# A change to a kernel

A Trainium2 kernel in raw Bass. Each change is traced through the code before it is run; then its result is given, and at the end why.

## The inputs

The reference program's inputs, by name, type and shape:

~~~text
L0_attn_hidden_states: float32 [8, 256, 128]
L0_attn_Wq: float32 [128, 128]
L0_attn_bq: float32 [128]
L0_attn_Wk: float32 [128, 128]
L0_attn_bk: float32 [128]
L0_attn_Wv: float32 [128, 128]
L0_attn_bv: float32 [128]
L0_attn_Wo: float32 [128, 128]
L0_attn_bo: float32 [128]
L0_attn_rel_k: float32 [41, 8]
L0_attn_rel_v: float32 [41, 8]
L0_ffn_gamma1: float32 [128]
L0_ffn_Wq: float32 [128, 128]
L0_ffn_bq: float32 [128]
L0_ffn_Wdown: float32 [128, 64]
L0_ffn_bdown: float32 [64]
L0_ffn_Wup: float32 [64, 256]
L0_ffn_bup: float32 [256]
L0_ffn_Wo: float32 [128, 128]
L0_ffn_bo: float32 [128]
L0_ffn_gamma2: float32 [128]
L0_ffn_Wg: float32 [128, 8]
L0_ffn_bg: float32 [8]
L0_ffn_We: float32 [8, 128, 128]
L1_attn_gamma: float32 [128]
L1_attn_w_q: float32 [128, 128]
L1_attn_w_kv: float32 [128, 256]
L1_attn_w_out: float32 [128, 128]
L1_ffn_gate_w: float32 [8, 128]
L1_ffn_gate_b: float32 [8]
L1_ffn_w1: float32 [8, 128, 176]
L1_ffn_b1: float32 [8, 176]
L1_ffn_w3: float32 [8, 128, 176]
L1_ffn_b3: float32 [8, 176]
L1_ffn_w2: float32 [8, 176, 128]
L1_ffn_b2: float32 [8, 128]
L1_ffn_sw1: float32 [128, 176]
L1_ffn_sb1: float32 [176]
L1_ffn_sw3: float32 [128, 176]
L1_ffn_sb3: float32 [176]
L1_ffn_sw2: float32 [176, 128]
L1_ffn_sb2: float32 [128]
~~~

## The kernel

This version passes the check below. Parts that the changes do not touch are left out, as marked.

~~~python
from contextlib import ExitStack
import concourse.bass as bass
from concourse import mybir
F32 = mybir.dt.float32
ALU = mybir.AluOpType
ACT = mybir.ActivationFunctionType
AX_X = mybir.AxisListType.X
P = 128
B = 8
S = 256
C = S // P
E = 128
H0, D0 = 16, 8
REL = 20
NREL = 2 * REL + 1
QI = P // H0
RT = S // QI
RTC = RT // C
PAIRS = RT // 2
L = 64
NE = 8
H1, D1 = 8, 16
# ... lines 23 to 27 left out
LN_EPS = 1e-5
RMS_EPS = 1e-6
# ... lines 30 to 35 stand in the diff
WEIGH = PAIR0 + STEPS_PER_PAIR * (PAIRS + 3)
PV_STEPS = 8
# ... lines 38 to 40 left out
def counted(name, n):
    return [(name, k) for k in range(n)]
def once(*names):
    return [(name, 0) for name in names]
EARLY = (once("norm1", "root1", "scale1", "turn1", "down", "up")
# ... lines 46 to 52 stand in the diff
    return {piece: first + n * (last + 1 - first) // len(pieces) for n, piece in enumerate(pieces)}
# ... lines 54 to 67 stand in the diff
    for name, n in cols:
        out[name] = (at, n)
        at += n
# ... lines 71 to 77 stand in the diff
            return ctx.enter_context(nc.sbuf_tensor(name, list(shape), F32))
        def sem(name, per):
            return ctx.enter_context(nc.semaphore(name)), per
        def view(t, off, dims, p0=0, np_=P):
            a = t[:]
            row = a.ap[0][0]
            return bass.AP(a.tensor, p0 * row + off, [[row, np_]] + [list(d) for d in dims])
        def wait(eng, signal, t, k):
            s, per = signal
            value = t * per + max(k, 0)
            if isinstance(value, int) and value <= 0:
                return
            eng.wait_ge(s, value)
        w = sb("w", P, W_N)
        r = sb("r", P, R_N)
        def wc(name, a=0, b=None, p0=0, p1=P):
            at, n = W_AT[name]
            return w[p0:p1, at + a:at + (n if b is None else b)]
        def rc(name):
            at, n = R_AT[name]
            return r[:, at:at + n]
        def rbc(name, copies):
# ... lines 100 to 126 stand in the diff
        rvm = sb("rvm", P, 512)
        w2 = sb("w2", P, RT, D0)
        relo = sb("relo", P, C, E)
        rden = sb("rden", P, C, H0)
        on = sb("on", P, C, E)
# ... lines 132 to 134 left out
        xl = sb("xl", P, C, E)
        hh = sb("hh", P, C, E)
# ... lines 137 to 143 stand in the diff
        lg = sb("lg", P, C, H0 * H0)
        lmx = sb("lmx", P, C, H0)
# ... lines 146 to 148 left out
        o3, o3T = at1, atT
        y = sb("y", P, C, E)
        ysq = sb("ysq", P, E)
        ss = sb("ss", P, C)
# ... lines 153 to 161 stand in the diff
        sc = sb("sc", P, C, NE)
        smx, ssum = sb("smx", P, C), sb("ssum", P, C)
        bi = sb("bi", P, C, NE)
        above, tied = sb("above", P, C, NE, NE), sb("tied", P, C, NE, NE)
        rank = sb("rank", P, C, NE)
        rw = sb("rw", P, C, NX)
# ... lines 168 to 173 stand in the diff
        b_s, b_t = bank[0:2], bank[2:4]
        b_rv, b_o = bank[4], bank[5]
# ... lines 176 to 188 stand in the diff
        rv_ps, rv_masked, rv_sum = sem("rv_ps", 4), sem("rv_masked", 4), sem("rv_sum", 4)
        w2_out, relo_in = sem("w2_out", 16), sem("relo_in", 16)
        o_ps, o_steps, on_ready = sem("o_ps", 1), sem("o_steps", 1), sem("on_ready", 1)
        onT_ps, onT_ready, wo_ps, x1_ready = sem("onT_ps", 1), sem("onT_ready", 1), sem("wo_ps", 1), sem("x1_ready", 1)
        ln_b, rstd_b, h_ready, hT_ps, hT_ready = sem("ln_b", 5), sem("rstd_b", 1), sem("h_ready", 1), sem("hT_ps", 1), sem("hT_ready", 1)
        qd_ps, dT_ready, q1_ready, kv_ps, kv_ready = sem("qd_ps", 1), sem("dT_ready", 1), sem("q1_ready", 1), sem("kv_ps", 1), sem("kv_ready", 1)
        xl_ready, res_b = sem("xl_ready", 1), sem("res_b", 1)
        qk_prod, qk_sum, l_max, l_sub, l_exp = sem("qk_prod", 2), sem("qk_sum", 2), sem("l_max", 1), sem("l_sub", 1), sem("l_exp", 1)
        l_sum, l_rec, pv_prod, pv_sum, at_ready = sem("l_sum", 1), sem("l_rec", 1), sem("pv_prod", 2), sem("pv_sum", 2), sem("at_ready", 1)
        atT_ps, atT_ready, fo_ps, y_ready = sem("atT_ps", 1), sem("atT_ready", 1), sem("fo_ps", 1), sem("y_ready", 1)
        y_sq, ss_eps, rstd_y, h2_ready = sem("y_sq", 2), sem("ss_eps", 1), sem("rstd_y", 1), sem("h2_ready", 1)
        h2T_ps, h2T_ready, g_ps = sem("h2T_ps", 1), sem("h2T_ready", 1), sem("g_ps", 1)
        g_steps, g_exp, gate_ready = sem("g_steps", 3), sem("g_exp", 1), sem("gate_ready", 3)
        we_ps, acc_e = sem("we_ps", 4), sem("acc_e", 2 * NE)
# ... lines 203 to 210 stand in the diff
        rwT_ps, rwT_ready = sem("rwT_ps", 1), sem("rwT_ready", 1)
        ab_ps, a_ready, u_ready, tanh_ready, hid_ready = sem("ab_ps", NCH), sem("a_ready", NCH), sem("u_ready", NCH), sem("tanh_ready", NCH), sem("hid_ready", NCH)
        eo_ps, eo_acc = sem("eo_ps", C * EG), sem("eo_acc", C * NX)
        stored = sem("stored", 16)
# ... lines 215 to 231 left out
        def _(sp):
# ... lines 233 to 246 stand in the diff
            def met(mark):
                if not isinstance(mark[1], int) or mark[1] > 0:
                    sp.wait_ge(*mark)
            def body(t):
# ... lines 251 to 253 left out
                if not isinstance(t, int) or t > 0:
                    xn_before, xres_before = due(xn_ready, t, 0), due(xres_ready, t, 0)
                    at = t * (S * E) if isinstance(t, int) else sp.snap(t * (S * E))
# ... lines 257 to 263 left out
                for qi in range(QI):
                    dst = view(qr, qi * H0, [[P, RT], [1, H0]], qi * D0, D0)
# ... lines 266 to 269 left out
                sp.dma_start(d_w2.rearrange("r q h d -> (q h) r d"), w2[:]).then_inc(w2_out[0], 16)
                met(rel_written)
                sp.dma_start(relo[:], d_w2.rearrange("(c r) q h d -> (r q) c (h d)", c=C)).then_inc(relo_in[0], 16)
# ... lines 273 to 276 left out
            sp.wait_ge(stored[0], 16 * B)
        @block.scalar
# ... lines 279 to 287 stand in the diff
                if free:
                    wait(act, *free)
                act.activation(dst, src, copy).then_inc(done[0], 1)
            def attention(t, step):
                if step == TURN:
                    evict(t, xnT_ps, 1, xnT_ready, b_t[0][:, 0:S], xnT[:], (v_ps, t, 0))
                elif step == PROJECT:
                    wait(act, qk_ps, t, 1)
# ... lines 296 to 302 stand in the diff
                        weights(t, p)
# ... lines 304 to 307 left out
            def weights(t, p):
                wait(act, max_ready, t, p + 1)
                wait(act, pT_ps, t, p - 1)
                for j in range(2):
                    a = act.activation(pm[:, p % 2, j], b_s[p % 2][:, j * S:(j + 1) * S], exp,
                                       bias=nmx[:, 2 * p + j:2 * p + j + 1])
                a.then_inc(exp_ready[0], 1)
            def move_pT(t, p):
# ... lines 316 to 318 left out
                src = view(b_t[p % 2], 0, [[P, 2], [2 * P, 2], [1, P]])
                dst = view(pT, 2 * p * P, [[RT * P, 2], [P, 2], [1, P]])
# ... lines 321 to 331 stand in the diff
                elif name == "turn_mix":
                    evict(t, atT_ps, 1, atT_ready, m0[:, 0:S], atT[:], (fo_ps, t, 0))
# ... lines 334 to 343 left out
                elif name == "turn3":
                    evict(t, h3T_ps, 1, h3T_ready, m0[:, 0:S], h3T[:], (v3_ps, t, 0))
# ... lines 346 to 355 stand in the diff
                    act.activation(sq[:, n], (m0, m1)[n % 2][:], ACT.Square, scale=0.5 ** 0.5,
                                   bias=half_root[:]).then_inc(sq_ready[0], 1)
# ... lines 358 to 364 left out
                elif name == "chunk":
                    if n < NCH:
                        wait(act, ab_ps, t, n + 1)
                        wait(act, u_ready, t, n - 1)
                        act.activation(ha[:, n % 2], (m0, m1)[n % 2][:, 0:S], idn, scale=0.5,
                                       bias=wc("b1", n, n + 1)).then_inc(a_ready[0], 1)
                    if 1 <= n <= NCH:
                        wait(act, u_ready, t, n)
                        wait(act, hid_ready, t, n - 2)
# ... lines 374 to 380 stand in the diff
        def _(pool):
            g = nc.gpsimd
            g.memset(expo[:], -0.5)
            g.memset(half_root[:], 0.5 ** 0.5)
# ... lines 385 to 390 stand in the diff
                    wait(pool, x_loaded, t, 16)
                    if isinstance(t, int):
                        pool.wait_ge(r_in[0], 16)
                    wait(pool, x1_ready, t, 0)
                    g.tensor_tensor(xres[:], xin[:], rbc("bo", C), ALU.add).then_inc(xres_ready[0], 1)
# ... lines 396 to 411 left out
            def rest(t, name, n):
# ... lines 413 to 419 left out
                    g.tensor_tensor(xl[:], xl[:], rbc("fbo", C), ALU.add).then_inc(res_b[0], 1)
# ... lines 421 to 424 left out
                elif name == "turn2":
                    wait(pool, y_ready, t, 1)
                    wait(pool, x3_ready, t, 0)
                    g.tensor_tensor(x2[:], x1[:], y[:], ALU.add).then_inc(x1_sum[0], 1)
# ... lines 429 to 434 stand in the diff
                elif name == "store":
# ... lines 436 to 438 left out
            pool.wait_ge(w_folded[0], 1)
# ... lines 440 to 442 left out
        def _(dve):
            v = nc.vector
# ... lines 445 to 468 stand in the diff
                a.then_inc(steps[0], 1)
                wait(dve, steps, t, 1)
                v.tensor_tensor(mv[:], st[:, :, 1:3], st[:, :, 4:6], ALU.add)
                v.tensor_tensor(st[:, :, 0], st[:, :, 1], st[:, :, 4], ALU.subtract).then_inc(steps[0], 1)
                wait(dve, steps, t, 2)
                v.tensor_scalar(mv[:, :, 0], mv[:, :, 0], 0.5, None, ALU.mult)
                v.scalar_tensor_tensor(st[:, :, 3], st[:, :, 0], E / 4, st[:, :, 0], ALU.mult, ALU.mult).then_inc(steps[0], 1)
# ... lines 476 to 483 left out
            def attention(t, step):
# ... lines 485 to 491 left out
                elif step == SPLIT:
# ... lines 493 to 506 stand in the diff
                    if part == 0 and p < PAIRS:
# ... lines 508 to 540 left out
            def rel_values(t, k):
                wait(dve, rv_ps, t, k + 1)
                wait(dve, rv_sum, t, k)
                v.tensor_tensor(rvm[:].rearrange("p (r q d) -> p r q d", r=8, q=QI),
                                b_rv[:].rearrange("p (r q d) -> p r q d", r=8, q=QI),
                                view(w, W_AT["query_mask"][0], [[0, 8], [1, QI], [0, D0]]), ALU.mult).then_inc(rv_masked[0], 1)
# ... lines 547 to 549 left out
                v.tensor_reduce(w2[:, 8 * k:8 * k + 8, :], view(rvm, 0, [[QI * D0, 8], [1, D0], [D0, QI]]), AX_X, ALU.add).then_inc(rv_sum[0], 1)
# ... lines 551 to 556 stand in the diff
                elif name == "scale1":
# ... lines 558 to 561 left out
                elif name == "down":
                    wait(dve, qd_ps, t, 1)
                    v.tensor_tensor(q1[:], m0[:, 0:S].rearrange("p (c e) -> p c e", c=C), rbc("fbq", C), ALU.add).then_inc(q1_ready[0], 1)
                elif name == "up":
                    wait(dve, kv_ps, t, 1)
                    v.tensor_tensor(kv1[:], m1[:].rearrange("p (c e) -> p c e", c=C), rbc("fbkv", C), ALU.add).then_inc(kv_ready[0], 1)
# ... lines 568 to 627 left out
                elif name == "experts":
                    c, half = n // 2, n % 2
# ... lines 630 to 639 left out
                elif name == "norm3":
# ... lines 641 to 643 left out
                    v.tensor_scalar(ve_b[:, 1], ve_b[:, 0], NORM_GUARD, None, ALU.mult).then_inc(var_c[0], 1)
                    wait(dve, var_c, t, 1)
                    v.scalar_tensor_tensor(ve_b[:, 0], mv_b[:, :, 1], 1 / E, ve_b[:, 1], ALU.mult, ALU.max).then_inc(var_c[0], 1)
# ... lines 647 to 649 left out
                    normed(h3, x2, mv_b, rs_b[:, 0]).then_inc(h3_ready[0], 1)
# ... lines 651 to 666 stand in the diff
                    v.tensor_tensor(x3[:], m0[:, 0:S].rearrange("p (c e) -> p c e", c=C), x2[:], ALU.add).then_inc(x3_ready[0], 1)
# ... lines 668 to 695 left out
                    v.tensor_tensor(tied[:], tied[:], view(w, W_AT["earlier"][0], [[0, C], [NE, NE], [1, NE]]), ALU.mult).then_inc(sc_steps[0], 1)
# ... lines 697 to 731 left out
        def _(pe):
            mm = nc.tensor.matmul
# ... lines 734 to 737 left out
            def chunk(ap, c):
                return ap[:, c * P:(c + 1) * P]
# ... lines 740 to 744 left out
            def attention(t, step):
# ... lines 746 to 749 left out
                elif step == PROJECT:
# ... lines 751 to 753 left out
                    mm(b_t[1][:, S:2 * S], wc("WkT"), xnT[:], start=True, stop=True).then_inc(qk_ps[0], 1)
                    wait(pe, onT_ready, t, 0)
                    wait(pe, x1_ready, t, 0)
                    for c in range(C):
                        mm(chunk(b_o, c), chunk(xnT, c), wc("WqT_dh"), start=True, stop=True)
                        a = mm(chunk(b_rv, c), chunk(xnT, c), wc("WvT"), start=True, stop=True)
                    a.then_inc(v_ps[0], 1)
                elif PAIR0 <= step < WEIGH:
# ... lines 762 to 772 stand in the diff
                    elif part == 2 and p >= 3:
# ... lines 774 to 776 left out
                elif step == TURN_OUT:
                    wait(pe, on_ready, t, 1)
                    turned(b_o, on).then_inc(onT_ps[0], 1)
                elif step == PROJECT_OUT:
                    wait(pe, onT_ready, t, 1)
                    for c in range(C):
                        a = mm(chunk(b_rv, c), chunk(onT, c), wc("WoT"), start=True, stop=True)
                    a.then_inc(wo_ps[0], 1)
# ... lines 785 to 821 stand in the diff
                                                chunk(pm[:, p % 2, j], kc), ident)
                a.then_inc(pT_ps[0], 1)
            def relative_values(t, p):
                pT_wait(t, p)
                if p % 4 == 0:
                    wait(pe, rv_masked, t, p // 4)
# ... lines 828 to 837 stand in the diff
                if name == "turn1":
# ... lines 839 to 845 stand in the diff
                    wait(pe, hT_ready, t, 1)
                    for c in range(C):
                        mm(chunk(m0, c), chunk(hT, c), wc("fWq"), start=True, stop=True)
                    mm(m1[0:L, 0:S], wc("fWdown"), hT[:], start=True, stop=True).then_inc(qd_ps[0], 1)
# ... lines 850 to 856 stand in the diff
                    turned(m0, at1).then_inc(atT_ps[0], 1)
# ... lines 858 to 870 left out
                elif name == "experts":
                    c, half = n // 2, n % 2
# ... lines 873 to 876 left out
                    mm((m0, m1)[half][:], chunk(h2T, c), wc("fWe", half * 512, half * 512 + 512), start=True, stop=True).then_inc(we_ps[0], 1)
                elif name == "turn3":
                    wait(pe, h3_ready, t, 1)
                    turned(m0, h3).then_inc(h3T_ps[0], 1)
                elif name == "qkv3":
                    wait(pe, h3T_ready, t, 1)
                    mm(m1[:, 0:S], wc("aWq"), h3T[:], start=True, stop=True)
                    mm(m1[:, S:2 * S], wc("aWk"), h3T[:], start=True, stop=True).then_inc(qk3_ps[0], 1)
# ... lines 885 to 911 stand in the diff
                    wait(pe, o3_ready, t, 1)
                    turned(m1, o3).then_inc(o3T_ps[0], 1)
                elif name == "out3":
                    wait(pe, o3T_ready, t, 1)
# ... lines 916 to 926 left out
                elif name == "chunk":
                    if n < NCH:
# ... lines 929 to 931 left out
                        bk = (m0, m1)[n % 2]
# ... lines 933 to 940 left out
                elif name == "join":
                    c, group = n // EG, n % EG
                    dst = (m1, m0)[n % 2]
# ... lines 944 to 960 left out
def kernel(**inputs):
# ... lines 962 to 967 left out
    def tall(x):
        return np.concatenate([x, np.zeros((P - x.shape[0], x.shape[1]), f)])
# ... lines 970 to 981 left out
    kvf = a["L0_ffn_Wup"].reshape(L, H0, 2, D0)
    bkv = a["L0_ffn_bup"].reshape(H0, 2, D0)
    WqT = a["L0_attn_Wq"].T
    dh = lambda x: x.reshape(-1, H0, D0).transpose(0, 2, 1).reshape(-1, E)
    parts = {
# ... lines 987 to 993 stand in the diff
        "bq": col(a["L0_attn_bq"]), "bk": col(a["L0_attn_bk"]),
        "rk_first": col(np.tile(a["L0_attn_rel_k"][0], H0)), "rk_last": col(np.tile(a["L0_attn_rel_k"][-1], H0)),
# ... lines 996 to 1002 stand in the diff
        "W1": by_chunk(a["L1_ffn_w1"].transpose(1, 0, 2), a["L1_ffn_sw1"]).reshape(E, -1),
        "W3": by_chunk(a["L1_ffn_w3"].transpose(1, 0, 2), a["L1_ffn_sw3"]).reshape(E, -1),
# ... lines 1005 to 1011 stand in the diff
    arrays = {
# ... lines 1013 to 1019 stand in the diff
    }
# ... lines 1021 to 1030 left out
~~~

## The check

Each version is built for the chip and then run in the instruction-level simulator with its race detector on. The run must end, and the outputs must be finite and agree with the reference within bounds. A version can fail by a data race, a semaphore race, a deadlock, NaN or inf, wrong values, a read of memory that it has not written, or a refusal by the build. The simulator fills memory that was never written with NaN and refuses most reads of bytes that still belong to an earlier tile.

## Change 1, to the kernel above

~~~diff
--- before.py
+++ after.py
@@ -30,6 +30,15 @@
 NORM_GUARD = 1e-24 / E
 DEN_GUARD = 1e-5
 TOP_K = 2
+NMM = 96
+KB = 64
+NKB = S // KB
+NEAR = 32
+WIN = KB + 2 * NEAR
+TV0, TV1 = S - P - (REL // QI + 1) * QI, S + NEAR
+TV = TV1 - TV0
+CORNER = REL // QI + 1
+TVC = (CORNER + 1) * QI
 EG = 3
 NORM, SCALE, TURN, PROJECT, SPLIT, PAIR0 = 0, 1, 2, 3, 4, 8
 STEPS_PER_PAIR = 3
@@ -46,7 +55,7 @@
          + [("dot", 0), ("dot_sum", 0), ("dot", 1), ("dot_sum", 1), ("soft", 0), ("soft_sum", 0),
             ("mix", 0), ("mix_sum", 0), ("mix", 1), ("mix_sum", 1), ("mix_scale", 0)]
          + once("turn_mix", "out1", "root2", "scale2", "turn2", "gate", "gate_norm") + counted("experts", 2 * C)
-         + once("norm3", "scale3", "turn3", "qkv3") + counted("taylor", H1) + counted("weigh3", C)
+         + once("norm3", "scale3", "turn3", "qkv3", "sum3") + counted("taylor", H1) + counted("weigh3", C)
          + once("divide3", "turn_o3", "out3", "norm4", "scale4", "turn4"))
 LATE = once("route", "rank") + counted("chunk", NCH + 2) + once("turn_rw") + counted("join", C * EG) + once("store")
 def spread(pieces, first, last):
@@ -54,14 +63,14 @@
 EARLY_FIRST = 10
 PIECE_STEP = {**spread(EARLY, EARLY_FIRST, STEPS - 1), **spread(LATE, 0, EARLY_FIRST - 1)}
 PIECES_AT = [[x for x in LATE + EARLY if PIECE_STEP[x] == step] for step in range(STEPS)]
-W_COLS = [("ident", P), ("head_mask", H0), ("query_mask", QI), ("parity_mask", 2), ("earlier", NE * NE), ("half", P),
+W_COLS = [("ident", P), ("head_mask", H0), ("query_mask", QI), ("head_mask3", H1), ("earlier", NE * NE), ("half", P),
           ("WqT", E), ("WqT_dh", E), ("WkT", E), ("WvT", E), ("WoT", E),
           ("bq", 1), ("bk", 1), ("rk_first", 1), ("rk_last", 1),
           ("gamma1", 1), ("gamma2", 1), ("gamma3", 1), ("bdown", 1), ("b1", NCH), ("b3", NCH),
-          ("fWq", E), ("fWdown", L), ("fWo", E), ("fWg", NE), ("fWe", NE * E),
+          ("fWq", E), ("fWdown", L), ("fWup", 2 * E), ("fWo", E), ("fWg", NE), ("fWe", NE * E),
           ("aWq", E), ("aWk", E), ("aWv", E), ("aWo", E), ("gateT", NE),
           ("W1", NCH * P), ("W3", NCH * P), ("W2main", NX * E), ("W2rem", NX * E)]
-R_COLS = [("bq_dh", E), ("bv", E), ("bo", E), ("fbq", E), ("fbkv", 2 * E), ("fbo", E),
+R_COLS = [("bq_dh", E), ("bv", E), ("rv_first", D0), ("rv_last", D0), ("bo", E), ("fbq", E), ("fbkv", 2 * E), ("fbo", E),
           ("fbg", NE), ("gate_b", NE)]
 def offsets(cols):
     out, at = {}, 0
@@ -71,7 +80,7 @@
     return out, at
 W_AT, W_N = offsets(W_COLS)
 R_AT, R_N = offsets(R_COLS)
-def build(nc, x_in, wpack, rpack, fWup, b2, relkT, relv, out):
+def build(nc, x_in, wpack, rpack, b2, relkT, relv, out):
     ctx = ExitStack()
     with ctx:
         def sb(name, *shape):
@@ -100,27 +109,27 @@
             at, n = R_AT[name]
             return view(r, at, [[0, copies], [1, n]])
         ident = wc("ident")
-        wup = sb("wup", L, 2 * E)
         b2s = sb("b2s", NX, E)
         expo = sb("expo", P, 8)
         half_root = sb("half_root", P, 1)
-        TKN, TKP = 2 * S, 2 * S + QI
-        ek = sb("ek", D0, TKP)
+        TKN = 2 * S
         tk = sb("tk", QI * D0, TKN)
-        TVN = S + P
-        ev = sb("ev", 1, (TVN + P) * D0)
-        tv = sb("tv", P, TVN * D0)
+        tkw = sb("tkw", P, KB // QI, WIN)
+        tv = sb("tv", P, TV * D0)
+        tv_right, tv_left = sb("tv_right", P, TVC * D0), sb("tv_left", P, TVC * D0)
         xin = sb("xin", P, C, E)
         xres = sb("xres", P, C, E)
         st_a, mv_a, ve_a, rs_a = sb("st_a", P, C, 6), sb("mv_a", P, C, 2), sb("ve_a", P, C), sb("rs_a", P, C)
         xn = sb("xn", P, C, E)
         xnT = sb("xnT", P, S)
         qT = sb("qT", P, S)
-        kT3 = sb("kT3", P, 3, S)
+        kT = sb("kT", P, NKB, S)
+        bkf, bkl = sb("bkf", P, 1), sb("bkl", P, 1)
         qdh = sb("qdh", P, C, E)
-        v9 = sb("v9", P, C, H0, D0 + 1)
+        V9 = H0 * (D0 + 1)
+        v9 = sb("v9", P, 2 * C * V9 + NMM)
         qbd = sb("qbd", P, RT // 2, P)
-        qr = sb("qr", QI * D0, RT, P)
+        qr = sb("qr", P, RT, P)
         nmx = sb("nmx", P, RT)
         pm = sb("pm", P, 2, 2, S)
         pT = sb("pT", P, C, RT, P)
@@ -137,7 +146,7 @@
         hT = sb("hT", P, S)
         h2 = h3 = xf = hh
         h2T = h3T = xfT = hT
-        dT = sb("dT", L, S)
+        dT = sb("dT", P, S)
         q1 = sb("q1", P, C, E)
         kv1 = sb("kv1", P, C, 2 * E)
         prod = sb("prod", P, C, H0 * H0 * D0)
@@ -153,9 +162,13 @@
         gl = sb("gl", P, C, NE)
         gmx, gsum = sb("gmx", P, C), sb("gsum", P, C)
         x2 = sb("x2", P, C, E)
-        q3 = sb("q3", P, 2, S)
+        q3 = sb("q3", P, S)
+        q3h = sb("q3h", P, H1, S)
         k3 = sb("k3", P, S)
-        v17 = sb("v17", P, C, H1, D1 + 1)
+        V17 = H1 * (D1 + 1)
+        v17 = sb("v17", P, C * V17 + NMM)
+        vsum = sb("vsum", P, V17)
+        o17 = sb("o17", P, C, V17)
         sq = prod[:].rearrange("p c (h q) -> p (c h) q", q=2 * S).rearrange("p h (c q) -> p h c q", c=C)
         den3 = sb("den3", P, C, H1)
         x3 = sb("x3", P, C, E)
@@ -168,6 +181,8 @@
         rwT = sb("rwT", NX, S)
         ha = sb("ha", P, 2, S)
         hu = sb("hu", P, NCH, S)
+        EK, EV = 2 * S + QI, S + NEAR + P
+        ek, ev = hu[:].rearrange("p n s -> p (n s)")[:, 0:EK], prod[:].rearrange("p c n -> p (c n)")[:, 0:EV * D0]
         ht = sb("ht", P, 2, S)
         xo = sb("xo", P, C, E)
         bank = [ctx.enter_context(nc.psum_tensor(f"bank{j}", [P, 512], F32)) for j in range(8)]
@@ -176,13 +191,14 @@
         m0, m1 = bank[6], bank[7]
         d_qdh = nc.dram_tensor("d_qdh", [S, D0, H0], F32, kind="Internal").ap()
         d_w2 = nc.dram_tensor("d_w2", [RT, QI, H0, D0], F32, kind="Internal").ap()
-        d_ev = nc.dram_tensor("d_ev", [TVN + P, D0], F32, kind="Internal").ap()
+        d_ev = nc.dram_tensor("d_ev", [EV, D0], F32, kind="Internal").ap()
         w_in0, w_in1, r_in, small_in = (sem(n, 16) for n in ("w_in0", "w_in1", "r_in", "small_in"))
         rel_in, tk_in, ev_out, tv_in = (sem(n, 16) for n in ("rel_in", "tk_in", "ev_out", "tv_in"))
+        tables_ready = sem("tables_ready", 1)
         zeroed, ones_set, rel_filled, w_folded = (sem(n, 1) for n in ("zeroed", "ones_set", "rel_filled", "w_folded"))
         x_loaded, xres_ready, ln_a, rstd_a, xn_ready = sem("x_loaded", 16), sem("xres_ready", 1), sem("ln_a", 5), sem("rstd_a", 1), sem("xn_ready", 1)
         xnT_ps, xnT_ready, qk_ps, v_ps = sem("xnT_ps", 1), sem("xnT_ready", 1), sem("qk_ps", 1), sem("v_ps", 1)
-        qT_ready, kT_ready, kT3_ready, qdh_ready, v_ready = sem("qT_ready", 1), sem("kT_ready", 1), sem("kT3_ready", 1), sem("qdh_ready", 1), sem("v_ready", 1)
+        qT_ready, kT_ready, qdh_ready, v_ready = sem("qT_ready", 1), sem("kT_ready", NKB), sem("qdh_ready", 1), sem("v_ready", 2)
         qdh_out, qr_in, qbd_ready = sem("qdh_out", 16), sem("qr_in", 16 * QI), sem("qbd_ready", 4)
         s_ps, max_ready, exp_ready = sem("s_ps", PAIRS), sem("max_ready", PAIRS), sem("exp_ready", PAIRS)
         pT_ps, pT_even, pT_odd = sem("pT_ps", PAIRS), sem("pT_even", PAIRS // 2), sem("pT_odd", PAIRS // 2)
@@ -203,8 +219,9 @@
         x1_sum, x2_ready = sem("x1_sum", 1), sem("x2_ready", 1)
         ln_c, var_c, rstd_c, h3_ready = sem("ln_c", 5), sem("var_c", 2), sem("rstd_c", 1), sem("h3_ready", 1)
         h3T_ps, h3T_ready, qk3_ps, qk3_ready = sem("h3T_ps", 1), sem("h3T_ready", 1), sem("qk3_ps", 1), sem("qk3_ready", 1)
+        q3h_ready, vsum_ps, vsum_ready = sem("q3h_ready", 1), sem("vsum_ps", 1), sem("vsum_ready", 1)
         v3_ps, v3_ready, s3_ps, sq_ready = sem("v3_ps", 1), sem("v3_ready", 1), sem("s3_ps", H1), sem("sq_ready", H1)
-        o3_ps, o3_den, o3_ready, o3T_ps, o3T_ready = sem("o3_ps", 1), sem("o3_den", 2), sem("o3_ready", 1), sem("o3T_ps", 1), sem("o3T_ready", 1)
+        o3_ps, o3_den, o3_ready, o3T_ps, o3T_ready = sem("o3_ps", 1), sem("o3_den", 3), sem("o3_ready", 1), sem("o3T_ps", 1), sem("o3T_ready", 1)
         ao_ps, x3_ready = sem("ao_ps", 1), sem("x3_ready", 1)
         ln_d, rstd_d, xf_ready, xfT_ps, xfT_ready = sem("ln_d", 5), sem("rstd_d", 1), sem("xf_ready", 1), sem("xfT_ps", 1), sem("xfT_ready", 1)
         r_ps, r_steps, r_exp, sc_steps, rw_ready = sem("r_ps", 1), sem("r_steps", 2), sem("r_exp", 1), sem("sc_steps", 8), sem("rw_ready", 1)
@@ -233,14 +250,14 @@
             n0 = W_AT["fWq"][0]
             sp.dma_start(w[:, 0:n0], wpack[:, 0:n0]).then_inc(w_in0[0], 16)
             sp.dma_start(xin[:], x_in[0].rearrange("(c p) e -> p c e", p=P)).then_inc(x_loaded[0], 16)
-            sp.dma_start(w[:, n0:], wpack[:, n0:]).then_inc(w_in1[0], 16)
             sp.wait_ge(rel_filled[0], 1)
             for qi in range(QI):
-                sp.dma_start(tk[qi * D0:(qi + 1) * D0, :], ek[:, QI - 1 - qi:QI - 1 - qi + TKN]).then_inc(tk_in[0], 16)
+                sp.dma_start(tk[qi * D0:(qi + 1) * D0, :], ek[0:D0, QI - 1 - qi:QI - 1 - qi + TKN]).then_inc(tk_in[0], 16)
             sp.wait_ge(rel_filled[0], 2)
-            sp.dma_start(d_ev.rearrange("m d -> (m d)").rearrange("(a n) -> a n", a=1), ev[:]).then_inc(ev_out[0], 16)
+            sp.dma_start(d_ev.rearrange("m d -> (m d)").rearrange("(a n) -> a n", a=1), ev[0:1]).then_inc(ev_out[0], 16)
             sp.wait_ge(ev_out[0], 16)
-            sp.dma_start(tv[:], bass.AP(d_ev.tensor, 0, [[D0, P], [1, TVN * D0]])).then_inc(tv_in[0], 16)
+            sp.dma_start(tv[:], bass.AP(d_ev.tensor, TV0 * D0, [[D0, P], [1, TV * D0]])).then_inc(tv_in[0], 16)
+            sp.dma_start(w[:, n0:], wpack[:, n0:]).then_inc(w_in1[0], 16)
             def due(signal, t, k):
                 value = t * signal[1] + k
                 return signal[0], value if isinstance(value, int) else sp.snap(value)
@@ -279,9 +296,8 @@
         def _(act):
             copy, idn, exp = ACT.Copy, ACT.Identity, ACT.Exp
             act.dma_start(r[:], rpack.partition_broadcast(P)).then_inc(r_in[0], 16)
-            act.dma_start(ek[:, S - REL + QI - 1:S + REL + QI], relkT).then_inc(rel_in[0], 16)
-            act.dma_start(ev[:, (S - 1 - REL) * D0:(S + REL) * D0], relv).then_inc(rel_in[0], 16)
-            act.dma_start(wup[:], fWup).then_inc(small_in[0], 16)
+            act.dma_start(ek[0:D0, S - REL + QI - 1:S + REL + QI], relkT).then_inc(rel_in[0], 16)
+            act.dma_start(ev[0:1, (S - 1 - REL) * D0:(S + REL) * D0], relv).then_inc(rel_in[0], 16)
             act.dma_start(b2s[:], b2).then_inc(small_in[0], 16)
             def evict(t, ps, k, done, src, dst, free=None):
                 wait(act, ps, t, k)
@@ -296,7 +312,10 @@
                     wait(act, qbd_ready, t, 0)
                     act.activation(qT[:], b_t[1][:, 0:S], idn, bias=wc("bq")).then_inc(qT_ready[0], 1)
                     wait(act, s_ps, t, 0)
-                    act.activation(kT3[:, 1, :], b_t[1][:, S:2 * S], idn, bias=wc("bk")).then_inc(kT_ready[0], 1)
+                    for u in range(NKB):
+                        if u:
+                            act.activation(kT[:, u, 0:u * KB], b_t[1][:, S:S + u * KB], idn, bias=bkf[:])
+                        act.activation(kT[:, u, u * KB:], b_t[1][:, S + u * KB:2 * S], idn, bias=bkl[:]).then_inc(kT_ready[0], 1)
                 elif PAIR0 <= step < WEIGH:
                     p, part = divmod(step - PAIR0, STEPS_PER_PAIR)
                     if part == 0 and p < PAIRS:
@@ -321,11 +340,13 @@
                 act.activation(dst, src, copy).then_inc(pT_odd[0], 1)
             def rest(t, name, n):
                 if name == "turn1":
+                    if isinstance(t, int):
+                        act.wait_ge(w_folded[0], 2)
                     evict(t, hT_ps, 1, hT_ready, m0[:, 0:S], hT[:], (qd_ps, t, 0))
                 elif name == "down":
                     wait(act, qd_ps, t, 1)
                     wait(act, kv_ps, t, 0)
-                    act.activation(dT[:], m1[0:L, 0:S], idn, bias=wc("bdown", p1=L)).then_inc(dT_ready[0], 1)
+                    act.activation(dT[0:L], m1[0:L, 0:S], idn, bias=wc("bdown", p1=L)).then_inc(dT_ready[0], 1)
                 elif name == "soft":
                     wait(act, l_sub, t, 1)
                     act.activation(lg[:], lg[:], exp, scale=float(D0) ** -0.5).then_inc(l_exp[0], 1)
@@ -346,10 +367,13 @@
                 elif name == "qkv3":
                     wait(act, qk3_ps, t, 1)
                     wait(act, s3_ps, t, 0)
-                    act.activation(k3[:], m1[:, S:2 * S], copy)
-                    for j in range(2):
-                        a = act.activation(q3[:, j], m1[:, 0:S], copy, scale=wc("parity_mask", j, j + 1))
-                    a.then_inc(qk3_ready[0], 1)
+                    wait(act, q3h_ready, t, 0)
+                    act.activation(q3[:], m1[:, 0:S], copy)
+                    act.activation(k3[:], m1[:, S:2 * S], copy).then_inc(qk3_ready[0], 1)
+                elif name == "sum3":
+                    wait(act, vsum_ps, t, 1)
+                    wait(act, o3_den, t, 0)
+                    act.activation(vsum[:], m1[:, 0:V17], copy).then_inc(vsum_ready[0], 1)
                 elif name == "taylor":
                     wait(act, o3_ps, t, 0)
                     wait(act, s3_ps, t, n + 1)
@@ -374,7 +398,7 @@
                         act.activation(ht[:, (n - 1) % 2], hu[:, n - 1], ACT.Tanh).then_inc(tanh_ready[0], 1)
                 elif name == "turn_rw":
                     evict(t, rwT_ps, 1, rwT_ready, m0[0:NX, 0:S], rwT[:], (eo_ps, t, 0))
-            act.wait_ge(w_folded[0], 2)
+            act.wait_ge(w_folded[0], 1)
             act.wait_ge(ones_set[0], 1)
             turns(act, attention, rest)
         @block.gpsimd
@@ -385,6 +409,8 @@
             g.memset(v9[:], 1.0)
             g.memset(v17[:], 1.0)
             g.memset(rw[:], 1.0)
+            g.memset(dT[:], 0.0)
+            g.memset(tkw[QI * D0:], 0.0)
             g.memset(qr[:], 0.0).then_inc(ones_set[0], 1)
             def attention(t, step):
                 if step == NORM:
@@ -429,6 +455,11 @@
                 elif name == "norm3":
                     wait(pool, var_c, t, 2)
                     g.tensor_tensor(rs_b[:, 0], ve_b[:, 0], expo[:, 0:C], ALU.pow).then_inc(rstd_c[0], 1)
+                elif name == "qkv3":
+                    wait(pool, qk3_ready, t, 1)
+                    wait(pool, s3_ps, t, 0)
+                    g.tensor_tensor(q3h[:], view(q3, 0, [[0, H1], [1, S]]),
+                                    view(w, W_AT["head_mask3"][0], [[1, H1], [0, S]]), ALU.mult).then_inc(q3h_ready[0], 1)
                 elif name == "norm4":
                     wait(pool, ln_d, t, 5)
                     g.tensor_tensor(rs_b[:, 0], ve_b[:, 0], expo[:, 0:C], ALU.pow).then_inc(rstd_d[0], 1)
@@ -445,24 +476,41 @@
             scale0 = float(D0) ** -0.5
             dve.wait_ge(rel_in[0], 32)
             lo, hi = S - REL + QI - 1, S + REL + QI
-            v.tensor_copy(view(ek, 0, [[1, lo]], 0, D0), view(ek, lo, [[0, lo]], 0, D0))
-            v.tensor_copy(view(ek, hi, [[1, TKP - hi]], 0, D0), view(ek, hi - 1, [[0, TKP - hi]], 0, D0)).then_inc(rel_filled[0], 1)
+            v.tensor_copy(view(hu, 0, [[1, lo]], 0, D0), view(hu, lo, [[0, lo]], 0, D0))
+            v.tensor_copy(view(hu, hi, [[1, EK - hi]], 0, D0), view(hu, hi - 1, [[0, EK - hi]], 0, D0)).then_inc(rel_filled[0], 1)
             lo, hi = S - 1 - REL, S + REL
-            v.tensor_copy(view(ev, 0, [[D0, lo], [1, D0]], 0, 1), view(ev, lo * D0, [[0, lo], [1, D0]], 0, 1))
-            v.tensor_copy(view(ev, hi * D0, [[D0, TVN + P - hi], [1, D0]], 0, 1),
-                          view(ev, (hi - 1) * D0, [[0, TVN + P - hi], [1, D0]], 0, 1)).then_inc(rel_filled[0], 1)
+            v.tensor_copy(view(prod, 0, [[D0, lo], [1, D0]], 0, 1), view(prod, lo * D0, [[0, lo], [1, D0]], 0, 1))
+            v.tensor_copy(view(prod, hi * D0, [[D0, EV - hi], [1, D0]], 0, 1),
+                          view(prod, (hi - 1) * D0, [[0, EV - hi], [1, D0]], 0, 1)).then_inc(rel_filled[0], 1)
             dve.wait_ge(w_in0[0], 16)
             dve.wait_ge(r_in[0], 16)
             for n in ("WqT", "WqT_dh", "bq"):
                 v.tensor_scalar(wc(n), wc(n), scale0, None, ALU.mult)
+            v.tensor_tensor(bkf[:], wc("bk"), wc("rk_first"), ALU.add)
+            v.tensor_tensor(bkl[:], wc("bk"), wc("rk_last"), ALU.add)
             v.tensor_scalar(rc("bq_dh"), rc("bq_dh"), scale0, None, ALU.mult).then_inc(w_folded[0], 1)
-            dve.wait_ge(w_in1[0], 16)
-            for n, gain in (("fWq", "gamma1"), ("fWdown", "gamma1"), ("fWg", "gamma2"), ("fWe", "gamma2"),
-                            ("aWq", "gamma3"), ("aWk", "gamma3"), ("aWv", "gamma3")):
-                v.tensor_scalar(wc(n), wc(n), wc(gain), None, ALU.mult)
-            v.tensor_scalar(wc("b1"), wc("b1"), 0.5, None, ALU.mult).then_inc(w_folded[0], 1)
-            dve.wait_ge(w_folded[0], 2)
+            dve.wait_ge(w_folded[0], 1)
             dve.wait_ge(ones_set[0], 1)
+            def rel_tables():
+                dve.wait_ge(tk_in[0], 16 * QI)
+                dve.wait_ge(tv_in[0], 16)
+                at, n = S - KB + QI - NEAR, KB // QI
+                k = QI * D0
+                v.tensor_scalar(view(tkw, 0, [[WIN, n], [1, NEAR]], 0, k), view(tk, at, [[QI, n], [1, NEAR]], 0, k),
+                                tk[:, 0:1], None, ALU.subtract)
+                v.tensor_scalar(view(tkw, NEAR, [[WIN, n], [1, WIN - NEAR]], 0, k), view(tk, at + NEAR, [[QI, n], [1, WIN - NEAR]], 0, k),
+                                tk[:, TKN - 1:TKN], None, ALU.subtract)
+                for dst, x, end in ((tv_right, S, "rv_last"), (tv_left, TV0, "rv_first")):
+                    a = v.tensor_tensor(view(dst, 0, [[D0, TVC], [1, D0]]), view(tv, (x - TV0) * D0, [[D0, TVC], [1, D0]]),
+                                        view(r, R_AT[end][0], [[0, TVC], [1, D0]]), ALU.subtract)
+                a.then_inc(tables_ready[0], 1)
+            def fold_gains():
+                dve.wait_ge(w_in1[0], 16)
+                for n, gain in (("fWq", "gamma1"), ("fWdown", "gamma1"), ("fWg", "gamma2"), ("fWe", "gamma2"),
+                                ("aWq", "gamma3"), ("aWk", "gamma3"), ("aWv", "gamma3")):
+                    v.tensor_scalar(wc(n), wc(n), wc(gain), None, ALU.mult)
+                v.tensor_scalar(wc("b1"), wc("b1"), 0.5, None, ALU.mult).then_inc(w_folded[0], 1)
+                dve.wait_ge(w_folded[0], 2)
             def moments(t, src, st, mv, ve, steps):
                 for c in range(C):
                     a = v.bn_stats(st[:, c], src[:, c])
@@ -493,14 +541,19 @@
                     wait(dve, v_ps, t, 1)
                     wait(dve, qdh_out, t, 0)
                     v.tensor_tensor(qdh[:], b_o[:, 0:C * E].rearrange("p (c e) -> p c e", c=C), rbc("bq_dh", C), ALU.add).then_inc(qdh_ready[0], 1)
-                    wait(dve, kT_ready, t, 1)
-                    v.tensor_scalar(kT3[:, 0], kT3[:, 1], wc("rk_first"), None, ALU.add)
-                    v.tensor_scalar(kT3[:, 2], kT3[:, 1], wc("rk_last"), None, ALU.add).then_inc(kT3_ready[0], 1)
+                    if isinstance(t, int) and t == 0:
+                        rel_tables()
                     wait(dve, o_ps, t, 0)
                     for c in range(C):
-                        a = v.tensor_tensor(v9[:, c, :, 0:D0],
+                        a = v.tensor_tensor(view(v9, c * V9, [[D0 + 1, H0], [1, D0]]),
                                             view(b_rv, c * E, [[D0, H0], [1, D0]]),
                                             view(r, R_AT["bv"][0], [[D0, H0], [1, D0]]), ALU.add)
+                    a.then_inc(v_ready[0], 1)
+                    wait(dve, v_ready, t, 1)
+                    for c, end in enumerate(("rv_first", "rv_last")):
+                        a = v.tensor_tensor(view(v9, (C + c) * V9, [[D0 + 1, H0], [1, D0]]),
+                                            view(v9, c * V9, [[D0 + 1, H0], [1, D0]]),
+                                            view(r, R_AT[end][0], [[0, H0], [1, D0]]), ALU.add)
                     a.then_inc(v_ready[0], 1)
                 elif PAIR0 <= step < WEIGH:
                     p, part = divmod(step - PAIR0, STEPS_PER_PAIR)
@@ -551,6 +604,8 @@
             HH = H0 * H0
             def rest(t, name, n):
                 if name == "norm1":
+                    if isinstance(t, int) and t == 0:
+                        fold_gains()
                     wait(dve, x1_ready, t, 1)
                     moments(t, x1, st_b, mv_b, ve_b[:, 0], ln_b)
                     v.tensor_scalar(ve_b[:, 1], mv_b[:, :, 1], (1.0 + RMS_EPS) / E, LN_EPS * RMS_EPS, ALU.mult, ALU.add).then_inc(ln_b[0], 1)
@@ -651,16 +706,19 @@
                 elif name == "qkv3":
                     wait(dve, v3_ps, t, 1)
                     for c in range(C):
-                        a = v.tensor_copy(v17[:, c, :, 0:D1], view(m0, c * E, [[D1, H1], [1, D1]]))
+                        a = v.tensor_copy(view(v17, c * V17, [[D1 + 1, H1], [1, D1]]), view(m0, c * E, [[D1, H1], [1, D1]]))
                     a.then_inc(v3_ready[0], 1)
                 elif name == "divide3":
                     wait(dve, o3_ps, t, 1)
-                    v.tensor_scalar(den3[:], view(m0, D1, [[256, C], [D1 + 1, H1]]), DEN_GUARD, None, ALU.max).then_inc(o3_den[0], 1)
+                    wait(dve, vsum_ready, t, 1)
+                    v.tensor_tensor(o17[:], view(m0, 0, [[256, C], [1, V17]]), view(vsum, 0, [[0, C], [1, V17]]), ALU.add).then_inc(o3_den[0], 1)
                     wait(dve, o3_den, t, 1)
+                    v.tensor_scalar(den3[:], view(o17, D1, [[V17, C], [D1 + 1, H1]]), DEN_GUARD, None, ALU.max).then_inc(o3_den[0], 1)
+                    wait(dve, o3_den, t, 2)
                     v.reciprocal(den3[:], den3[:]).then_inc(o3_den[0], 1)
-                    wait(dve, o3_den, t, 2)
+                    wait(dve, o3_den, t, 3)
                     wait(dve, o3T_ps, t, 0)
-                    v.tensor_tensor(view(o3, 0, [[E, C], [D1, H1], [1, D1]]), view(m0, 0, [[256, C], [D1 + 1, H1], [1, D1]]),
+                    v.tensor_tensor(view(o3, 0, [[E, C], [D1, H1], [1, D1]]), view(o17, 0, [[V17, C], [D1 + 1, H1], [1, D1]]),
                                     view(den3, 0, [[H1, C], [1, H1], [0, D1]]), ALU.mult).then_inc(o3_ready[0], 1)
                 elif name == "out3":
                     wait(dve, ao_ps, t, 1)
@@ -762,11 +820,9 @@
                     p, part = divmod(step - PAIR0, STEPS_PER_PAIR)
                     if part == 0 and p < PAIRS:
                         if p == 0:
-                            wait(pe, kT3_ready, t, 1)
                             wait(pe, qr_in, t, 16 * QI)
                             if isinstance(t, int):
-                                pe.wait_ge(tk_in[0], 16 * QI)
-                                pe.wait_ge(tv_in[0], 16)
+                                pe.wait_ge(tables_ready[0], 1)
                         scores(t, p)
                     elif part == 1 and 1 <= p <= PAIRS:
                         turn_weights(t, p - 1)
@@ -785,37 +841,36 @@
             def weigh(t, part):
                 if part == 0:
                     wait(pe, qdh_ready, t, 1)
+                    wait(pe, v_ready, t, 2)
                 c, part = divmod(part, PV_STEPS // C)
                 n = H0 * C // PV_STEPS
                 for h in range(part * n, part * n + n):
                     at = c * 256 + h * (D0 + 1)
                     for kc in range(C):
-                        a = mm(b_o[:, at:at + D0 + 1], view(pT, (kc * RT + c * RTC) * P + h, [[H0, P]]),
-                               v9[:, kc, h], start=kc == 0, stop=kc == C - 1)
+                        v0 = (kc + C * (kc != c)) * V9 + h * (D0 + 1)
+                        a = mm(b_o[:, at:at + NMM], view(pT, (kc * RT + c * RTC) * P + h, [[H0, P]]),
+                               v9[:, v0:v0 + NMM], start=kc == 0, stop=kc == C - 1)
                 if c == C - 1 and h == H0 - 1:
                     a.then_inc(o_ps[0], 1)
             def scores(t, p):
                 wait(pe, exp_ready, t, p - 1)
                 if p % 4 == 0:
                     wait(pe, qbd_ready, t, p // 4 + 1)
+                    wait(pe, kT_ready, t, p // 4 + 1)
+                u = 2 * p * QI // KB
+                at = u * KB - NEAR
+                lo, hi = max(0, at), min(S, at + WIN)
                 for j in range(2):
                     i = 2 * p + j
-                    q0 = i * QI
-                    lo, hi = max(0, q0 - REL + 1), min(S, q0 + QI - 1 + REL)
-                    first = True
-                    for n, (a, b) in enumerate(((0, lo), (lo, hi), (hi, S))):
-                        if a < b:
-                            mm(b_s[p % 2][:, j * S + a:j * S + b], qbd[:, i % (RT // 2)], kT3[:, n, a:b], start=first,
-                               stop=n != 1, skip_group_check=True)
-                            first = False
-                    a = mm(b_s[p % 2][:, j * S + lo:j * S + hi], qr[:, i],
-                           tk[:, S - q0 + lo:S - q0 + hi], start=False, stop=True, skip_group_check=True)
+                    mm(b_s[p % 2][:, j * S:(j + 1) * S], qbd[:, i % (RT // 2)], kT[:, u], start=True, stop=False, skip_group_check=True)
+                    a = mm(b_s[p % 2][:, j * S + lo:j * S + hi], qr[:, i], tkw[:, KB // QI - 1 - i % (KB // QI), lo - at:hi - at],
+                           start=False, stop=True, skip_group_check=True)
                 a.then_inc(s_ps[0], 1)
             def turn_weights(t, p):
                 wait(pe, exp_ready, t, p + 1)
                 pT_wait(t, p - 2)
                 if p == 1:
-                    wait(pe, kT_ready, t, 1)
+                    wait(pe, kT_ready, t, NKB)
                 for j in range(2):
                     for kc in range(C):
                         a = nc.tensor.transpose(b_t[p % 2][:, (j * 2 + kc) * P:(j * 2 + kc + 1) * P],
@@ -828,10 +883,15 @@
                     wait(pe, v_ready, t, 1)
                 for j in range(2):
                     i = 2 * p + j
+                    c = i // RTC
                     at = i % 8 * QI * D0
-                    for kc in range(C):
-                        q = (TVN - QI - (i * QI + P - kc * P)) * D0
-                        a = mm(b_rv[:, at:at + QI * D0], pT[:, kc, i], tv[:, q:q + QI * D0], start=kc == 0, stop=kc == C - 1)
+                    n = QI * D0 * (2 if i % 8 < 7 else 1)
+                    x = S - QI - i % RTC * QI - TV0
+                    corner = RTC - CORNER <= i < RTC + CORNER
+                    a = mm(b_rv[:, at:at + n], pT[:, c, i], tv[:, x * D0:x * D0 + n], start=True, stop=not corner)
+                    if corner:
+                        other = (RTC - 1 - i if c == 0 else RTC + CORNER - 1 - i) * QI * D0
+                        a = mm(b_rv[:, at:at + n], pT[:, 1 - c, i], (tv_right, tv_left)[c][:, other:other + n], start=False, stop=True)
                 if p % 4 == 3:
                     a.then_inc(rv_ps[0], 1)
             def rest(t, name, n):
@@ -839,7 +899,7 @@
                     wait(pe, h_ready, t, 1)
                     if isinstance(t, int):
                         pe.wait_ge(w_folded[0], 2)
-                        pe.wait_ge(small_in[0], 32)
+                        pe.wait_ge(small_in[0], 16)
                     wait(pe, eo_acc, t, 0)
                     turned(m0, hh).then_inc(hT_ps[0], 1)
                 elif name == "down":
@@ -850,7 +910,7 @@
                 elif name == "up":
                     wait(pe, dT_ready, t, 1)
                     for c in range(C):
-                        a = mm(m1[:, c * S:(c + 1) * S], chunk(dT, c), wup[:], start=True, stop=True)
+                        a = mm(m1[:, c * S:(c + 1) * S], chunk(dT, c), wc("fWup"), start=True, stop=True)
                     a.then_inc(kv_ps[0], 1)
                 elif name == "turn_mix":
                     wait(pe, at_ready, t, 1)
@@ -885,27 +945,29 @@
                     for c in range(C):
                         a = mm(chunk(m0, c), chunk(h3T, c), wc("aWv"), start=True, stop=True)
                     a.then_inc(v3_ps[0], 1)
+                elif name == "sum3":
+                    wait(pe, v3_ready, t, 1)
+                    wait(pe, qk3_ready, t, 1)
+                    for kc in range(C):
+                        a = mm(m1[:, 0:V17], wc("half"), v17[:, kc * V17:(kc + 1) * V17], start=kc == 0, stop=kc == C - 1)
+                    a.then_inc(vsum_ps[0], 1)
                 elif name == "taylor":
                     if n == 0:
-                        wait(pe, v3_ready, t, 1)
-                        wait(pe, qk3_ready, t, 1)
+                        wait(pe, q3h_ready, t, 1)
+                    if n == 1:
+                        wait(pe, vsum_ready, t, 1)
                     wait(pe, sq_ready, t, n - 1)
-                    p0 = 2 * D1 * (n // 2)
                     for kc in range(C):
-                        a = mm((m0, m1)[n % 2][:, kc * S:(kc + 1) * S], k3[p0:p0 + 2 * D1, kc * P:(kc + 1) * P],
-                               q3[p0:p0 + 2 * D1, n % 2], start=True, stop=True)
+                        a = mm((m0, m1)[n % 2][:, kc * S:(kc + 1) * S], chunk(k3, kc), q3h[:, n], start=True, stop=True)
                     a.then_inc(s3_ps[0], 1)
                 elif name == "weigh3":
                     if n == 0:
                         wait(pe, sq_ready, t, H1)
-                    for kc in range(C):
-                        mm(m0[:, n * 256:n * 256 + H1 * (D1 + 1)], wc("half"), v17[:, kc], start=n == 0 and kc == 0,
-                           stop=False, skip_group_check=True)
                     for h in range(H1):
-                        at = n * 256 + h * (D1 + 1)
+                        at = h * (D1 + 1)
                         for kc in range(C):
-                            a = mm(m0[:, at:at + D1 + 1], chunk(sq[:, h, kc], n), v17[:, kc, h], start=False,
-                                   stop=kc == C - 1, skip_group_check=True)
+                            a = mm(m0[:, n * 256 + at:n * 256 + at + NMM], chunk(sq[:, h, kc], n),
+                                   v17[:, kc * V17 + at:kc * V17 + at + NMM], start=kc == 0, stop=kc == C - 1)
                     if n == C - 1:
                         a.then_inc(o3_ps[0], 1)
                 elif name == "turn_o3":
@@ -987,7 +1049,7 @@
         "ident": np.eye(P, dtype=f),
         "head_mask": (i[:, None] // D0 == np.arange(H0)).astype(f),
         "query_mask": (i[:, None] // H0 == QI - 1 - np.arange(QI)).astype(f),
-        "parity_mask": (i[:, None] // D1 % 2 == np.arange(2)).astype(f) * f(D1 ** -0.5),
+        "head_mask3": (i[:, None] // D1 == np.arange(H1)).astype(f) * f(D1 ** -0.5),
         "earlier": np.broadcast_to(np.tril(np.ones((NE, NE), f), -1).reshape(1, -1), (P, NE * NE)),
         "half": np.full((P, P), 0.5, f),
         "WqT": WqT, "WqT_dh": dh(WqT), "WkT": a["L0_attn_Wk"].T, "WvT": a["L0_attn_Wv"].T, "WoT": a["L0_attn_Wo"].T,
@@ -996,7 +1058,8 @@
         "gamma1": col(a["L0_ffn_gamma1"]), "gamma2": col(a["L0_ffn_gamma2"]), "gamma3": col(a["L1_attn_gamma"]),
         "bdown": tall(col(a["L0_ffn_bdown"])),
         "b1": by_chunk(a["L1_ffn_b1"], a["L1_ffn_sb1"]).T, "b3": by_chunk(a["L1_ffn_b3"], a["L1_ffn_sb3"]).T,
-        "fWq": a["L0_ffn_Wq"], "fWdown": a["L0_ffn_Wdown"], "fWo": a["L0_ffn_Wo"], "fWg": a["L0_ffn_Wg"],
+        "fWq": a["L0_ffn_Wq"], "fWdown": a["L0_ffn_Wdown"], "fWo": a["L0_ffn_Wo"],
+        "fWup": tall(np.concatenate([kvf[:, :, 0].reshape(L, E), kvf[:, :, 1].transpose(0, 2, 1).reshape(L, E)], 1)), "fWg": a["L0_ffn_Wg"],
         "fWe": a["L0_ffn_We"].transpose(1, 0, 2).reshape(E, NE * E),
         "aWq": a["L1_attn_w_q"], "aWk": a["L1_attn_w_kv"][:, :E], "aWv": a["L1_attn_w_kv"][:, E:], "aWo": a["L1_attn_w_out"],
         "gateT": a["L1_ffn_gate_w"].T,
@@ -1005,7 +1068,8 @@
         "W2main": w2_all[:, :P].transpose(1, 0, 2).reshape(P, -1), "W2rem": w2_rem.reshape(P, -1),
     }
     rows = {
-        "bq_dh": dh(a["L0_attn_bq"][None]), "bv": a["L0_attn_bv"], "bo": a["L0_attn_bo"], "fbq": a["L0_ffn_bq"],
+        "bq_dh": dh(a["L0_attn_bq"][None]), "bv": a["L0_attn_bv"],
+        "rv_first": a["L0_attn_rel_v"][0], "rv_last": a["L0_attn_rel_v"][-1], "bo": a["L0_attn_bo"], "fbq": a["L0_ffn_bq"],
         "fbkv": np.concatenate([bkv[:, 0].reshape(-1), bkv[:, 1].T.reshape(-1)]), "fbo": a["L0_ffn_bo"],
         "fbg": a["L0_ffn_bg"], "gate_b": a["L1_ffn_gate_b"],
     }
@@ -1013,7 +1077,6 @@
         "x_in": a["L0_attn_hidden_states"],
         "wpack": np.concatenate([parts[n] for n, _ in W_COLS], 1),
         "rpack": np.concatenate([rows[n].reshape(-1) for n, _ in R_COLS]),
-        "fWup": np.concatenate([kvf[:, :, 0].reshape(L, E), kvf[:, :, 1].transpose(0, 2, 1).reshape(L, E)], 1),
         "b2": np.concatenate([a["L1_ffn_b2"], a["L1_ffn_sb2"][None]]),
         "relkT": a["L0_attn_rel_k"].T,
         "relv": a["L0_attn_rel_v"].reshape(1, -1),
~~~

### Trace

1. Hunks in order.
- Constants: NMM=96, KB=64, NKB=4, NEAR=32, WIN=128, TV0=104, TV1=288, TV=184, CORNER=3, TVC=32; new piece "sum3".
- W_COLS gains `head_mask3`, `fWup`; R_COLS gains `rv_first`, `rv_last`.
- Buffers: `tkw`, `tv_right/left`, `kT`[P,4,S], `bkf/bkl`, flat `v9`, `v17`, `qr` and `dT` on 128 partitions, `q3h`, `vsum`, `o17`. `ek` (520 columns) aliases `hu`, `ev` (416 rows) aliases `prod`.
- Semaphores: `tables_ready`, `kT_ready` per 4, `v_ready` per 2, `q3h_ready`, `vsum_ps`, `vsum_ready`, `o3_den` per 3.
- SP: the second weight DMA moves last. ACT: `kT` in four blocks, "sum3", start wait `w_folded` 1.
- Pool: memsets of `dT`, `tkw[64:]`; `q3h`.
- DVE: `rel_tables`, `fold_gains`, extra `v9` blocks, `o17`.
- PE: widened matmuls in `weigh`, `relative_values`, "weigh3"; new `scores`, "sum3", "taylor".

2. Aliases. Can `hu` or `prod` be written before the start-up DMAs have read `ek`, `ev`? The `tk` DMAs are covered by `dve.wait_ge(tk_in[0], 16 * QI)` in `rel_tables` at SPLIT of t=0. `tv_in` follows `sp.wait_ge(ev_out[0], 16)`. The EARLY pieces start at step 10, after step 4. The writers of `hu` and `prod` are left out, except ACT's `sq` write, which waits `s3_ps` on a PE that has passed `tables_ready`. No printed writer comes earlier.

3. Bounds and first writes. `tk` row qi reads `ek[7-qi : 7-qi+512]`, maximum 519 < 520. `tv` reads `d_ev` rows up to 104+127+183 = 414 < 416, and `ev` is filled over 0..235, 235..276 (DMA), 276..416. `rel_tables`: at = 256-64+8-32 = 168, last column 168+56+127 = 351 < 512. `tv_right` reads from 152·8, 256 elements, ending at 1472 = TV·D0. `tkw[64:]` and `dT` are zeroed by Pool before the `ones_set` increment on the `qr` memset; ACT and DVE wait on it, so `dT[0:L]` and PE's reads follow. `v9` and `v17` pads come from the 1.0 memsets. The largest `v9` read is 3·144+135+96 = 663 ≤ 672; `v17` reads 136+119+96 = 351 ≤ 368.

4. Space, floats per partition. Removed: `wup` 256, `ek` 520, `ev` 4096, `tv` 3072, `kT3` 768, `q3` 256 net, about 8970. Added: `tkw` 1024, `tv` 1472, corners 512, `kT` 1024, `v9` +384, `q3h` 2048, `v17` +96, `vsum` 136, `o17` 272, `w` +262, about 7250. The total falls.

5. `w_folded`. ACT starts at value 1, which comes on a DVE instruction issued after `bkf`, `bkl`. `b1`, `bdown` and the gammas lie before `fWq`, so they arrive with `w_in0`. ACT reads the halved `b1` in "chunk", after its wait for 2 at "turn1". PE waits for 2 at "turn1". `fold_gains` is in "norm1", which precedes "turn1". `w_in1` depends only on SP's start-up chain, so no cycle forms. `small_in` now has one DMA, matching 16.

6. Scores. For i=0: u=0, at=-32, window keys 0..96, `tkw` slot 7, source column 168+56+32+key = 256+key = S-q0+key, as before. For i=9: u=1, at=32, slot 6, column 168+48+(key-32) = 184+key = 256-72+key. For i=31: u=3, keys 160..256. Keys below u·KB carry `bkf` and the window subtracts `tk[:,0]`; keys from u·KB carry `bkl` and subtract the last column. NEAR=32 ≥ REL, so keys outside the window are clamped. j=1's `start=True` clears the bits of j=0 only after j=0's group has finished. `kT_ready` waits are p//4+1 = u+1.

7. Widened matmuls. In `weigh`, head h writes columns at..at+96 with `start` at kc=0, which clears the bank's bits, overwrites, and then adds kc=1. Later heads start at higher columns, so head h's first 9 stay intact, and matmuls complete in program order per the Trainium skill, "TensorE: Matmul & The Clock Gate". Ends: 135+96 = 231 < 256, 487 < 512. "weigh3": 119+96 = 215. `relative_values`: i%8=6 writes 384..512; `tv` read maximum (144·8)+128 = 1280. Corners i=13..18: `other` is 128, 64, 0, 128, 64, 0, plus n ≤ 256. For i=15, x would be 256 for chunk 1, giving `tv_right` offset 0. For i=16, x = 248-128 = 120 = TV0+16, offset 128, which matches. The index arithmetic agrees.

8. `v_ready` and bank `b_rv`. The first increment follows the last read of `b_rv`; `relative_values` waits 1 and `weigh` waits 2. The second DVE group reads `v9` after `wait(dve, v_ready, t, 1)`. `v9` rewrite is behind `wait(dve, o_ps, t, 0)`.

9. "sum3" on `m1`. PE writes `m1[:, 0:136]` after `qk3_ready`, which sits on ACT's last `m1` read. Taylor n=1 overwrites `m1` after `vsum_ready`. `vsum` is rewritten after `o3_den` t·3, past the `o17` add. `q3` is rewritten after `q3h_ready`, and `q3h` after `s3_ps`. All four are closed by printed waits.

10. Taylor n=0 on `m0`. Removed from it:
`wait(pe, v3_ready, t, 1)`, `wait(pe, qk3_ready, t, 1)`. Both now stand in "sum3", which precedes "taylor" in EARLY on the same PE stream, so DVE's copy out of `m0` into `v17` is complete before the write. `k3` is covered by the same wait.

11. Does ACT's `kT` write collide with a PE write into `b_t[1]`? `turn_weights` at p==1 waits `kT_ready` NKB, the last read. `kT` rewrite is behind `s_ps` t·PAIRS. DVE formerly waited `kT_ready` at SPLIT and now does not; its printed work there touches `b_o`, `b_rv`, not `b_t[1]`.

12. "divide3". DVE reads `m0` once into `o17` with one PSUM input, columns 0..136 and 256..392, all written by "weigh3". `o17` and `den3` are rewritten at t+1 on DVE after `o3_ps` and `vsum_ready`, far downstream of `o3_ready`. PE's next `m0` write ("out3", after `o3T_ready`) follows `o3_ready`. The value is Σsq·v + 0.5Σv, as in the old order.

13. Build. `tkw[QI * D0:]` is indexed on the handle at partition 64. Pointer scalars `tk[:, 0:1]` start at partition 0 with the input. The Pool product reads SBUF only, with step-0 dims. `weigh` and "weigh3" open and close groups per head in sequence. Overlapping PE writes and the two unsynchronised `tkw` writes (columns 0..32 and 32..128, disjoint) raise no conflict. `rel_tables` reads `tk` and `r`, both waited. The memset of `tkw[64:]` and DVE's writes cover different partitions.

14. Weighing. No printed access lacks an order, and the indices agree at the first, middle and last trips. The riskiest new access is the reuse of `m1` by "sum3" between "qkv3" and taylor n=1, closed by `wait(pe, qk3_ready, t, 1)` and `wait(pe, vsum_ready, t, 1)`. Next is the `hu`/`prod` alias, closed by the `tk_in` and `tv_in` waits. Residual risk lies in left-out lines whose step positions shift with "sum3", which would show as a race. The forecast is a pass.

Verdict before the run: it passes the check (chance of passing: 62 in 100).

### Result

The version failed with a data race.

~~~text
RaceCondition: Serialization hazard (Pool instruction with Q7 core 4 writing SBUF partitions 64-79 then Pool instruction with Q7 core 0 writing SBUF partitions 64-79): the earlier instruction is Pool instruction #10 and engine Pool is only synchronized with Pool instructions through #4 when the current instruction issues; two Q7 cores both reading, or both writing, the same 16 SBUF partitions at the same time can corrupt data and hang the Pool engine (seen on trn2 hardware). Make the Pool engine wait for the earlier instruction's completion before it issues the current one.
Earlier instruction:
I-998 :  PL Memset out=[dt.float32@dT_set:[[256, 128], [1, 256]]] mode=Const constant=0 
Current instruction:
I-999 :  PL Memset out=[dt.float32@tkw_set+65536:[[1024, 64], [1, 1024]]] mode=Const constant=0 
~~~

## Trying a fix

The message names two Pool memsets without a wait between them. The earlier, `g.memset(dT[:], 0.0)`, starts at partition 0, so core 4 writes partitions 64-79. The current one, `g.memset(tkw[QI * D0:], 0.0)`, starts at 64; cores are counted from the operand's start partition, so core 0 writes 64-79. Core 0 may reach it while core 4 is still on `dT`, and the two share those partitions though the tensors differ. The added `tkw` line set it off; `g.memset(qr[:], 0.0)` after it would meet the same shift. A repair must keep one core per partition group throughout, or add waits on both sides. Clearing all of `tkw` from partition 0 removes both shifts at once; DVE fills partitions 0-63 only after `ones_set`. The other printed Pool instructions start at partition 0.

~~~diff
--- before.py
+++ after.py
@@ -411,5 +411,5 @@
             g.memset(rw[:], 1.0)
             g.memset(dT[:], 0.0)
-            g.memset(tkw[QI * D0:], 0.0)
+            g.memset(tkw[:], 0.0)
             g.memset(qr[:], 0.0).then_inc(ones_set[0], 1)
             def attention(t, step):
~~~

Every printed start-up memset now begins at partition 0, so core k stays on partitions 16k to 16k+15 in `dT`, `tkw` and `qr`. The new overlap with DVE's writes to `tkw` is ordered by `dve.wait_ge(ones_set[0], 1)`, whose increment sits on the later `qr` memset. No count or space total changes. The remaining risk is a fault that this early stop hid, chiefly in the aliases or in left-out waits. Chance of passing: 82 in 100.

The patched version passed the check.

The run confirms that starting the `tkw` memset at partition 0 cures the fault; the patched version was not run on a chip. The patch keeps the whole change and drops no overlap; it adds only zeros in partitions 0-63, which DVE overwrites. The try's "A repair must keep one core per partition group throughout, or add waits on both sides" is too strict: with the `tkw[QI * D0:]` memset moved ahead of all the printed Pool memsets, one wait for its completion after it would do.

## Why change 1 failed

The rule that decides the case comes from the message: two Q7 cores must not both write, or both read, the same 16 SBUF partitions at once. The Trainium skill, "GPSIMD Engine Reference", agrees that consecutive Pool instructions are no barrier between cores. The message reports corruption and hangs on trn2. Before the change the printed Pool memsets all started at partition 0, so each partition kept one core and no wait was needed.

The trace in hindsight. No step compared the new Pool memsets with their neighbours on Pool. Step 13 saw the offset ("`tkw[QI * D0:]` is indexed on the handle at partition 64") but treated it as a build question. It then closed with "The memset of `tkw[64:]` and DVE's writes cover different partitions", testing the memset against DVE only. Step 3 ("zeroed by Pool before the `ones_set` increment") followed only the later accesses by other engines.

The printed run of memsets shows one that starts away from partition 0 between two that span all 128. That, with eight unsynchronised cores, called for the question of which core serves those partitions.

Step 14's "No printed access lacks an order" is therefore false. The bounds, space sums and indices of steps 3, 4, 6 and 7 are not what failed, and the patched version keeps them.

To carry over. When a change adds a GpSimd compute instruction whose operand starts at another partition than those of the Pool instructions near it, compare their partition ranges, even on different tensors. Check that a completion wait or an explicit drain separates them, that no group of 16 partitions is read by both or written by both, or that all start at the same partition.
